# Reordering of the entry phase: input and weight loads, the ScalarE and VectorE weight-split and routing schedules, the rotation-table doublings, and the PE filler matmuls

A Trainium2 kernel in raw Bass, reviewed for correctness before it was run.

## The reference

~~~python
import numpy as np
import jax
import jax.numpy as jnp
def _softmax(x, axis=-1):
    return jax.nn.softmax(x, axis=axis)
def _gelu(x):
    return jax.nn.gelu(x, approximate=True)
def _silu(x):
    return jax.nn.silu(x)
def _sigmoid(x):
    return jax.nn.sigmoid(x)
def _layernorm(x, axis=-1, eps=1e-05):
    m = jnp.mean(x, axis=axis, keepdims=True)
    v = jnp.var(x, axis=axis, keepdims=True)
    return (x - m) / jnp.sqrt(v + eps)
def _scatter_add(tgt, idx, src, axis=0):
    return tgt.at[idx].add(src)
def _segment_sum(src, seg, n):
    return jax.ops.segment_sum(src, seg, n)
kernel_name = 'mk_macaron_d1_jaxref_r4_7e7b45'
def setup_inputs(seed: int=0):
    np.random.seed(seed)
    _w = jnp.asarray
    def _L0_attn_setup():
        import jax, jax.numpy as jnp
        import numpy as np
        DT = 0.01
        DAMP_MIN = 0.0005
        BATCH, SEQ, D_IN, N_STATE = (16, 512, 256, 128)
        key = jax.random.key(seed)
        k1, k2, k3, k4, k5 = jax.random.split(key, 5)
        u = jax.random.normal(k1, (BATCH, SEQ, D_IN), jnp.float32)
        A_real = jnp.minimum(jax.random.normal(k2, (N_STATE,), jnp.float32) * 0.1 - DAMP_MIN, -DAMP_MIN)
        A_imag = jax.random.normal(k3, (N_STATE,), jnp.float32)
        B = jax.random.normal(k4, (N_STATE, D_IN), jnp.float32) * 0.02
        C = jax.random.normal(k5, (D_IN, N_STATE), jnp.float32) * 0.02
        return {'u': u, 'A_real': A_real, 'A_imag': A_imag, 'B': B, 'C': C}
    _L0_attn_in = _L0_attn_setup()
    def _L0_ffn_setup():
        import jax, jax.numpy as jnp
        import numpy as np
        B, S, D, E, F = (2, 512, 256, 8, 1024)
        key = jax.random.key(seed)
        ks = jax.random.split(key, 4)
        return {'hidden_states': jax.random.normal(ks[0], (B, S, D), dtype=jnp.float32), 'Wr': jax.random.normal(ks[1], (D, E), dtype=jnp.float32) * (1.0 / np.sqrt(D)), 'W1': jax.random.normal(ks[2], (E, D, F), dtype=jnp.float32) * (1.0 / np.sqrt(D)), 'b1': jnp.zeros((E, F), dtype=jnp.float32), 'W2': jax.random.normal(ks[3], (E, F, D), dtype=jnp.float32) * (1.0 / np.sqrt(F)), 'b2': jnp.zeros((E, D), dtype=jnp.float32)}
    _L0_ffn_in = _L0_ffn_setup()
    _d = {'L0_attn_u': _L0_attn_in['u'], 'L0_attn_A_real': _L0_attn_in['A_real'], 'L0_attn_A_imag': _L0_attn_in['A_imag'], 'L0_attn_B': _L0_attn_in['B'], 'L0_attn_C': _L0_attn_in['C'], 'L0_ffn_Wr': _L0_ffn_in['Wr'], 'L0_ffn_W1': _L0_ffn_in['W1'], 'L0_ffn_b1': _L0_ffn_in['b1'], 'L0_ffn_W2': _L0_ffn_in['W2'], 'L0_ffn_b2': _L0_ffn_in['b2']}
    _x0 = _d['L0_attn_u']
    _d['L0_attn_u'] = jax.random.normal(jax.random.fold_in(jax.random.key(seed), 1), (1, 4096, 256), dtype=_x0.dtype)
    del _x0
    return _d
def reference(L0_attn_u, L0_attn_A_real, L0_attn_A_imag, L0_attn_B, L0_attn_C, L0_ffn_Wr, L0_ffn_W1, L0_ffn_b1, L0_ffn_W2, L0_ffn_b2):
    def _L0_attn_ref(u, A_real, A_imag, B, C):
        import jax, jax.numpy as jnp
        import numpy as np
        DT = 0.01
        DAMP_MIN = 0.0005
        BATCH, SEQ, D_IN, N_STATE = (16, 512, 256, 128)
        dt = jnp.float32(DT)
        a = (A_real + 1j * A_imag).astype(jnp.complex64)
        denom = 1.0 - dt / 2 * a
        a_disc = (1.0 + dt / 2 * a) / denom
        B_disc = jnp.sqrt(dt) * B.astype(jnp.complex64) / denom[:, None]
        Bu = jnp.einsum('btd,nd->tbn', u, B_disc)
        def step(h, bu_t):
            h = a_disc * h + bu_t
            return (h, h)
        h0 = jnp.zeros((u.shape[0], a.shape[0]), jnp.complex64)
        _, hs = jax.lax.scan(step, h0, Bu)
        y = jnp.einsum('tbn,dn->btd', hs.real, C)
        return y
    def _L0_ffn_ref(hidden_states, Wr, W1, b1, W2, b2):
        import jax, jax.numpy as jnp
        import numpy as np
        B, S, D, E, F = (2, 512, 256, 8, 1024)
        b, s, d = hidden_states.shape
        e = Wr.shape[1]
        x = hidden_states.reshape(b * s, d)
        router_logits = x @ Wr
        router_probs = jax.nn.softmax(router_logits, axis=-1)
        expert_idx = jnp.argmax(router_probs, axis=-1)
        p_max = jnp.max(router_probs, axis=-1, keepdims=True)
        def expert_mlp(w1, bb1, w2, bb2):
            h = jax.nn.gelu(x @ w1 + bb1, approximate=False)
            return h @ w2 + bb2
        outs = jax.vmap(expert_mlp)(W1, b1, W2, b2)
        onehot = jax.nn.one_hot(expert_idx, e, dtype=x.dtype)
        next_states = jnp.einsum('te,etd->td', onehot, outs)
        out = p_max * next_states
        return out.reshape(b, s, d)
    x = L0_attn_u
    x = x + 0.5 * _L0_ffn_ref(_layernorm(x, axis=-1), L0_ffn_Wr, L0_ffn_W1, L0_ffn_b1, L0_ffn_W2, L0_ffn_b2)
    x = x + _L0_attn_ref(_layernorm(x, axis=-1), L0_attn_A_real, L0_attn_A_imag, L0_attn_B, L0_attn_C)
    x = x + 0.5 * _L0_ffn_ref(_layernorm(x, axis=-1), L0_ffn_Wr, L0_ffn_W1, L0_ffn_b1, L0_ffn_W2, L0_ffn_b2)
    return x
_drawn_inputs = setup_inputs
def setup_inputs(seed=0):
    import zlib
    import numpy as np
    out = dict(_drawn_inputs(seed))
    spreads = {'L0_ffn_b1': (0.0, 0.279), 'L0_ffn_b2': (0.0, 0.1)}
    factors = {}
    for name, (base, spread) in spreads.items():
        noise = np.random.default_rng([zlib.crc32(name.encode()), seed]).standard_normal(out[name].shape)
        drawn = base * np.exp(spread * noise) if base else spread * noise
        out[name] = jnp.asarray(drawn.astype(out[name].dtype))
    for name, factor in factors.items():
        out[name] = (out[name] * factor).astype(out[name].dtype)
    return out
~~~

## The kernel before

This version passed the check below.

Parts that the change does not touch are left out, as marked.

~~~python
import math
from contextlib import ExitStack
import concourse.bass as bass
from concourse import mybir
F32 = mybir.dt.float32
F16 = mybir.dt.float16
BF16 = mybir.dt.bfloat16
I32 = mybir.dt.int32
U32 = mybir.dt.uint32
U8 = mybir.dt.uint8
ALU = mybir.AluOpType
ACT = mybir.ActivationFunctionType
AX = mybir.AxisListType.X
ABSMAX = bass.bass_isa.ReduceOp.absmax
P = 128
T = 4096
D = 256
DC = D // P
E = 8
F = 1024
FC = F // P
N = 128
NJ = T // P
CH = 512
CT = CH // P
NC = T // CH
NT = NJ + E - 1
NTE = NT + NT % 2
STEP = P // E
PAIRS = 2
RW = D + 2
NB = E + 1
GR = 8
RING = 6
EPS = 1e-5
DT = 0.01
BIG = 8192.0
SX = 2.0 ** 10
TOP = 2.0 ** 14
HB = float(D)
EXPONENT = 0x7F800000
TINY = 1e-30
WE = DC * F
WB = 2 * WE * 2
LAG = 4
NW = 2 * E
# ... lines 47 to 53 left out
def macaron(nc, A):
    u, out = A["L0_attn_u"][0], A["out"][0]
    x1_dram = nc.dram_tensor("x_after_ffn1", [T, RW], F32, kind="Internal").ap()
    rec_dram = {ph: nc.dram_tensor(f"records_{ph}", [T, 4], F32, kind="Internal").ap() for ph in (1, 2)}
    x2_dram = nc.dram_tensor("x_after_ssm", [T, D], F32, kind="Internal").ap()
    ctx = ExitStack()
    with ctx:
        def sb(name, shape, dt=F32):
            return ctx.enter_context(nc.sbuf_tensor(name, shape, dt))
        def sem(name):
            return ctx.enter_context(nc.semaphore(name))
        ARENA = 15872
# ... lines 66 to 106 left out
        eid = sb("eid", [P, NT], I32)
        def view(at, *shape, dt=F32):
            size = 1
            for s in shape:
# ... lines 111 to 163 left out
        banks = ctx.enter_context(nc.psum_tensor("banks", [P, 8 * 512], F32))
# ... lines 165 to 168 left out
        xload = [sem(f"xload{c}") for c in range(NC)]
        wload = [sem(f"wload{t}") for t in range(NW)]
        iota_done = sem("iota_done")
        const_done = sem("const_done")
        par_t = sem("par_t")
        par_sb = sem("par_sb")
        dve_chain = sem("dve_chain")
        pool_chain = sem("pool_chain")
        rho_in = sem("rho_in")
        rho_out = sem("rho_out")
        ext_t = sem("ext_t")
        a_stats = sem("a_stats")
        a_nb = sem("a_nb")
        a_t = sem("a_t")
        a_xt = sem("a_xt")
        a_lg = sem("a_lg")
        a_ve = sem("a_ve")
        w_sum = sem("w_sum")
        w_sc = sem("w_sc")
        w_hi = sem("w_hi")
        w_lo = sem("w_lo")
        g_in = sem("g_in")
        owners = sem("owners")
        g_t = sem("g_t")
        g_max = sem("g_max")
        g_all = sem("g_all")
        inv_done = sem("inv_done")
        S = {}
# ... lines 197 to 205 left out
        s_stored = [sem(f"s_stored{k}") for k in range(2)]
        W1 = A["L0_ffn_W1"].rearrange("e (c p) f -> e p c f", p=P)
        W2 = A["L0_ffn_W2"].rearrange("e (c p) d -> e p c d", p=P)
        u_chunks = u.rearrange("(n i p) d -> n p i d", p=P, i=CT)
        x1_chunks = x1_dram.rearrange("(n i p) d -> n p i d", p=P, i=CT)
        x2_chunks = x2_dram.rearrange("(n i p) d -> n p i d", p=P, i=CT)
        def width(q):
            return P if q < NJ else STEP * (NT - q)
        def in_slot(k):
            return len(range(k, NT, RING))
        def weight_parts(e, which):
            a = big[:, (2 * e + which) * WB:(2 * e + which + 1) * WB].bitcast(F16)
            if which == 0:
                a = a.rearrange("p (h w) -> p h w", h=2)
            else:
                a = a.rearrange("p (f h d) -> p h f d", f=FC, h=2)
            return a[:, 0], a[:, 1]
        def raw(e, which):
            a = big[:, (2 * e + which + LAG) * WB:(2 * e + which + LAG + 1) * WB].bitcast(F32)
            return a if which == 0 else a.rearrange("p (f d) -> p f d", f=FC)
        braw = view(14336, D)
        craw = view(14592, DC, N)
        b1raw = view(14848, P)[0:E * FC]
        araw = sb("araw", [P, 2])
        NPAR = 6
        BATCHES = ((0, 1), (1, 3), (3, 5), (5, NC))
        block = ctx.enter_context(nc.Block())
        @block.sync
        def _(sp):
            def load_x(c):
                sp.dma_start(xall[:, c], u_chunks[c]).then_inc(xload[c], 16)
            load_x(0)
            sp.dma_start(wr[:], A["L0_ffn_Wr"].rearrange("(c p) e -> p c e", p=P)).then_inc(par_in, 16)
            sp.dma_start(araw[:, 0:1], A["L0_attn_A_real"].unsqueeze(1)).then_inc(par_in, 16)
            sp.dma_start(araw[:, 1:2], A["L0_attn_A_imag"].unsqueeze(1)).then_inc(par_in, 16)
            sp.dma_start(braw, A["L0_attn_B"]).then_inc(par_in, 16)
            sp.dma_start(craw, A["L0_attn_C"].rearrange("(c p) n -> p c n", p=P)).then_inc(par_in, 16)
            sp.dma_start(b1raw, A["L0_ffn_b1"].rearrange("e (c p) -> (e c) p", p=P)).then_inc(par_in, 16)
            for c in (1, 2):
                load_x(c)
            for e in range(E):
                for c in {1: (3, 4, 5), 2: (6, 7)}.get(e, ()):
                    load_x(c)
                if e >= E - 2:
                    sp.wait_ge(a_t, (e - E + 3) * NC // 2)
                    sp.wait_ge(a_stats, (e - E + 3) * NC // 2)
                for which, W in enumerate((W1, W2)):
                    at = (2 * e + which + LAG) * WB
                    sp.dma_start(big[:, at:at + WB].bitcast(F32).rearrange("p (c f) -> p c f", c=W.shape[2]), W[e]) \
                        .then_inc(wload[2 * e + which], 16)
            def load_b2(ph):
                if ph == 1:
                    sp.wait_ge(S[ph]["sorted_sb"], 1)
                    sp.wait_ge(w_lo, 2 * (E - 2) + 2)
                else:
                    sp.wait_ge(s_stored[0], 16 * (NC // 2))
                    sp.wait_ge(s_sq, NC // 2)
                sp.dma_start(b2b, A["L0_ffn_b2"].rearrange("e d -> (e d)").partition_broadcast(P)) \
                    .then_inc(S[ph]["b2in"], 16)
            def store_records(ph):
                sp.wait_ge(S[ph]["rec_ready"], 1)
                sp.dma_start(rec_dram[ph].rearrange("(p j) k -> p j k", p=P), records[:]).then_inc(S[ph]["rec_stored"], 16)
            store_records(1)
            load_b2(1)
            for k in range(RING):
                sp.wait_ge(S[1]["scat"][k], 16 * in_slot(k))
            for c in range(NC):
                sp.dma_start(xs[:, c * CT:(c + 1) * CT, :], x1_chunks[c]).then_inc(s_load[c], 16)
            for c in range(NC):
                sp.wait_ge(s_x2, c + 1)
                sp.dma_start(x2_chunks[c], xs[:, c * CT:(c + 1) * CT, 0:D]).then_inc(s_stored[2 * c // NC], 16)
                if c == NC - 2:
                    load_b2(2)
            store_records(2)
            for k in range(RING):
                sp.wait_ge(S[2]["scat"][k], 16 * in_slot(k))
        @block.gpsimd
        def _(pool):
# ... lines 284 to 288 left out
            pool.iota(token_i[:], [[P, NJ]], base=-(T // 2), channel_multiplier=1).then_inc(iota_done, 1)
            pool.wait_ge(rho_in, 1)
            pool.tensor_tensor(ev[:, 13:14], ev[:, 12:13], mhalf[:, 0:1], ALU.pow).then_inc(rho_out, 1)
            pool.wait_ge(a_ve, 1)
            chain.link(pool.tensor_tensor(rstd, xve, mhalf[:], ALU.pow))
            pool.tensor_tensor(shift, xneg, rstd, ALU.mult).then_inc(a_nb, 1)
            def tile_slots(ph):
                pool.wait_ge(S[ph]["slots"], 2)
# ... lines 297 to 352 left out
            for c in range(NC - 1):
# ... lines 354 to 356 left out
                pool.tensor_tensor(ev[:, 20:21], zi, sl, ALU.mult)
                pool.tensor_tensor(ev[:, 21:22], zr, sl, ALU.mult).then_inc(s_prod, 1)
                pool.wait_ge(s_prod, c + 1)
                pool.tensor_tensor(state[:, 0:1], ev[:, 18:19], ev[:, 20:21], ALU.add)
                pool.tensor_tensor(state[:, 1:2], ev[:, 19:20], ev[:, 21:22], ALU.subtract).then_inc(s_state, 1)
                if c == 0:
                    inverse_deviations(len(BATCHES) - 1)
# ... lines 364 to 373 left out
        def _(act):
            def turned_x(c):
                act.wait_ge(a_t, c + 1)
                if c >= 2:
                    act.wait_ge(a_lg, c - 1)
                for d in range(DC):
                    last = act.copy(xt[c % 2][:, d, :], bank[2 * (c % 2) + d][:])
                last.then_inc(a_xt, 1)
            def row_sums(e, which):
                act.wait_ge(wload[2 * e + which], 16)
                src = raw(e, which)
                to = dump if which == 0 else dump.rearrange("p (f d) -> p f d", f=FC)
                n = 2 * e + which
                if n:
                    act.wait_ge(w_sum, n)
                act.activation(to, src, ACT.Abs, accum_out=wsum[:, n:n + 1]).then_inc(w_sum, 1)
            def high_part(e, which):
                hi, lo = weight_parts(e, which)
                n = 2 * e + which
                act.wait_ge(w_sc, e + 1)
                if e >= 2:
                    act.wait_ge(w_lo, n - LAG + 1)
                act.activation(hi, raw(e, which), ACT.Copy, scale=wscale[:, n:n + 1]).then_inc(w_hi, 1)
            def odds(ph):
                act.wait_ge(S[ph]["diff"], 1)
                act.activation(rt[1], rt[0], ACT.Exp, bias=ln2[:, 0:1]).then_inc(S[ph]["exps"], 1)
            turned_x(0)
            turned_x(1)
            row_sums(0, 0)
            turned_x(2)
            row_sums(0, 1)
            turned_x(3)
            high_part(0, 0)
            high_part(0, 1)
            turned_x(4)
            row_sums(1, 0)
            row_sums(1, 1)
            turned_x(5)
            high_part(1, 0)
            row_sums(2, 0)
            turned_x(6)
            high_part(1, 1)
            row_sums(2, 1)
            turned_x(7)
            for e in range(2, E):
                high_part(e, 0)
                if e + 1 < E:
                    row_sums(e + 1, 0)
                    row_sums(e + 1, 1)
                high_part(e, 1)
                if e == 3:
                    odds(1)
            def ffn(ph):
                s = S[ph]
                act.activation(spare[:], mhalf[:, 0:1], ACT.Gelu)
                def norm(q):
                    if q >= 2:
                        act.wait_ge(s["turned"], q - 1)
                    act.wait_ge(s["gath"][q % RING], q // RING * 32 + 32)
                    w = width(q)
                    act.activation(xng[q % 2][0:w], xg[q % RING][0:w], ACT.Identity, bias=recf[0:w, q % RING, 0:1],
                                   scale=recf[0:w, q % RING, 1:2]).then_inc(s["xn"], 1)
                experts = {}
                def high_x(q):
# ... lines 438 to 442 left out
                    if q >= 2:
                        act.wait_ge(s["xt"], q - 1)
                        act.wait_ge(s["m1"], q * 2 - 2)
                    src = bank[6 + q % 2][:, 0:DC * P].rearrange("p (c t) -> p c t", c=DC)[:, :, 0:width(q)]
                    act.activation(xts[q % 2][:, 0, :, 0:width(q)], src, ACT.Copy, scale=xscale[:, bass.ds(e, 1)]).then_inc(s["xt_hi"], 1)
                norm(0)
                high_x(0)
# ... lines 450 to 452 left out
                for q in range(NT):
                    e = experts[q]
                    for half in range(2):
                        act.wait_ge(s["m1"], q * 2 + half + 1)
                        if half == 0 and q >= 2:
                            act.wait_ge(s["hsplit"], q * 2 - 2)
# ... lines 459 to 513 left out
        def _(dve):
# ... lines 515 to 518 left out
            link(dve.tensor_copy(part[:], part_i[:]))
            dve.tensor_scalar(ident[:], iota_r[:], part[:], None, ALU.is_equal).then_inc(const_done, 1)
            dve.tensor_scalar(onesf, iota_r[:], part[:], -1.0, ALU.is_lt, ALU.mult)
            link(dve.tensor_scalar(gbc, iota_r[:], part[:], BIG, ALU.is_equal, ALU.mult))
            link(dve.tensor_tensor(earlier[:], onesf, gbc, ALU.add))
            dve.memset(ones[:], 1.0)
            dve.memset(onesf, 1.0).then_inc(const_done, 1)
            dve.memset(one[:], 1.0)
            dve.memset(ln2[:], math.log(2.0))
            dve.tensor_scalar(rev[:], iota_r[:, 0:E], -1.0, float(E), ALU.mult, ALU.add)
            dve.tensor_copy(iota_h[:], iota_r[:])
            dve.tensor_copy(nmean[:], token_i[:])
            link(dve.memset(records[:, :, 3], 0.0))
            dve.tensor_copy(token_h[:, 0:NJ // 2, :], nmean[:, 0:NJ // 2].unsqueeze(2).to_broadcast([P, NJ // 2, PAIRS]))
            dve.tensor_scalar(token_h[:, NJ // 2:NJ, :],
                              nmean[:, NJ // 2:NJ].unsqueeze(2).to_broadcast([P, NJ // 2, PAIRS]), 1.0, None, ALU.add)
            dve.memset(wrc[:, :, E], 1.0 / D)
            def entry_stats(c):
                dve.wait_ge(xload[c], 16)
                for i in range(CT):
                    last = dve.bn_stats(xstat[:, c * CT + i, :], xall[:, c, i, :])
                last.then_inc(a_stats, 1)
                dve.wait_ge(a_stats, c + 1)
                for i in range(CT):
                    last = dve.bn_aggr(xmv[:, c * CT + i, :], xstat[:, c * CT + i, :])
                return last
            def weight_scales(e):
                two = slice(2 * e, 2 * e + 2)
                dve.wait_ge(w_sum, 2 * e + 2)
                link(dve.tensor_scalar(wsum[:, two], wsum[:, two], TINY, 1.0 / TOP, ALU.max, ALU.mult))
                link(dve.tensor_scalar(wmag[:, two].bitcast(I32), wsum[:, two].bitcast(I32), EXPONENT, None,
                                       ALU.bitwise_and))
                dve.reciprocal(wscale[:, two], wmag[:, two]).then_inc(w_sc, 1)
            def low_part(e, which):
                hi, lo = weight_parts(e, which)
                n = 2 * e + which
                dve.wait_ge(w_hi, n + 1)
                dve.scalar_tensor_tensor(lo, raw(e, which), wscale[:, n:n + 1], hi, ALU.mult, ALU.subtract) \
                    .then_inc(w_lo, 1)
            entry_stats(0)
            dve.wait_ge(par_t, 1)
            for c in range(DC):
                dve.scalar_tensor_tensor(wrc[:, c, 0:E], bank[5][:, E * FC:E * FC + E], -1.0 / D, wr[:, c, :], ALU.mult,
                                         ALU.add).then_inc(par_sb, 1)
            link(dve.tensor_copy(b1t[:], bank[5][:, 0:E * FC]))
            link(dve.tensor_reduce(bound[:, NW:NW + E], b1t[:].rearrange("p (e c) -> p e c", c=FC), AX, ALU.max,
                                   apply_absolute_value=True))
            dve.tensor_copy(bt[:], bank[4][:, 0:DC * N].rearrange("p (c n) -> p c n", c=DC))
            dve.tensor_copy(ct[:, 0:D], bank[4][:, DC * N:DC * N + D]).then_inc(par_sb, 1)
            entry_stats(1)
            dve.wait_ge(ext_t, 1)
            dve.tensor_copy(ct[:, D:D + NB], bank[7][:, 0:NB])
            entry_stats(2)
            col = lambda k: ev[:, k:k + 1]
            link(dve.tensor_scalar(ev[:, 0:2], araw[:], DT / 2, None, ALU.mult))
            dve.tensor_scalar(col(2), col(0), -1.0, 1.0, ALU.mult, ALU.add)
            dve.tensor_scalar(col(3), col(0), 1.0, None, ALU.add)
            link(dve.tensor_tensor(col(4), col(1), col(1), ALU.mult))
            dve.scalar_tensor_tensor(col(5), col(2), col(2), col(4), ALU.mult, ALU.add)
            link(dve.scalar_tensor_tensor(col(6), col(3), col(2), col(4), ALU.mult, ALU.subtract))
            dve.reciprocal(col(7), col(5))
            link(dve.tensor_tensor(col(8), col(2), col(3), ALU.add))
            link(dve.tensor_tensor(col(9), col(8), col(1), ALU.mult))
            dve.tensor_tensor(col(10), col(6), col(7), ALU.mult)
            link(dve.tensor_tensor(col(11), col(9), col(7), ALU.mult))
            dve.tensor_scalar(col(14), col(2), col(7), DT ** 0.5, ALU.mult, ALU.mult)
            dve.tensor_scalar(col(15), col(1), col(7), DT ** 0.5, ALU.mult, ALU.mult)
            link(dve.tensor_tensor(col(16), col(10), col(10), ALU.mult))
            dve.scalar_tensor_tensor(col(12), col(11), col(11), col(16), ALU.mult, ALU.add).then_inc(rho_in, 1)
            dve.wait_ge(rho_in, 1)
            dve.wait_ge(rho_out, 1)
            dve.tensor_tensor(rho[:], col(12), col(13), ALU.mult)
            dve.tensor_scalar(turn[:, 0, 0:1], col(10), col(13), None, ALU.mult)
            link(dve.tensor_scalar(turn[:, 1, 0:1], col(11), col(13), None, ALU.mult))
            def double(n):
                c0, s0 = turn[:, 0, 0:n], turn[:, 1, 0:n]
                cn, sn = turn[:, 0, n - 1:n], turn[:, 1, n - 1:n]
                dve.tensor_scalar(back[:, 0, 0:n], s0, sn, None, ALU.mult)
                link(dve.tensor_scalar(back[:, 1, 0:n], c0, sn, None, ALU.mult))
                dve.scalar_tensor_tensor(turn[:, 0, n:2 * n], c0, cn, back[:, 0, 0:n], ALU.mult, ALU.subtract)
                link(dve.scalar_tensor_tensor(turn[:, 1, n:2 * n], s0, cn, back[:, 1, 0:n], ALU.mult, ALU.add))
            def readout(part):
                col_a, col_b, how = (0, 1, ALU.subtract) if part == 0 else (1, 0, ALU.add)
                tmp = aa[:, part, :]
                link(dve.tensor_scalar(tmp, turn[:, col_b, :], col(15), None, ALU.mult))
                link(dve.scalar_tensor_tensor(back[:, part, :], turn[:, col_a, :], col(14), tmp, ALU.mult, how))
            def bounds_up():
                dve.wait_ge(g_t, 1)
                link(dve.tensor_reduce(gtop[0:NW + E, :], bank[7][0:NW + E, 0:P], AX, ALU.max))
                dve.tensor_scalar(gbc[0:NW + E, :], onesf[0:NW + E, :], gtop[0:NW + E, :], None, ALU.mult) \
                    .then_inc(g_max, 1)
            def product_scales():
                of = lambda t, k: t[:, 0:NW].rearrange("p (e k) -> p k e", k=2)[:, k, :]
                dve.wait_ge(g_all, 1)
                link(dve.tensor_copy(gall[:], bank[7][:, 256:256 + NW + E]))
                dve.tensor_scalar(inv1[:], of(gall, 0), 1.0 / SX, None, ALU.mult)
                link(dve.scalar_tensor_tensor(hpow[:], of(gall, 0), 2 * HB * TOP, gall[:, NW:NW + E], ALU.mult, ALU.add))
                link(dve.tensor_scalar(hpow[:].bitcast(I32), hpow[:].bitcast(I32), EXPONENT, None, ALU.bitwise_and))
                link(dve.scalar_tensor_tensor(inv2[:], of(gall, 1), 1.0 / TOP, hpow[:], ALU.mult, ALU.mult))
# ... lines 618 to 631 left out
            def route_choose(ph):
# ... lines 633 to 637 left out
                dve.tensor_tensor(je(onehot), rev[:].unsqueeze(1).to_broadcast([P, NJ, E]), over_e(first),
                                  ALU.is_equal).then_inc(s["onehot"], 1)
                dve.tensor_tensor(je(rt[0]), logits[:], over_e(top), ALU.subtract).then_inc(s["top"], 1)
            def route_odds(ph):
                s = S[ph]
                dve.wait_ge(s["top"], 1)
                dve.wait_ge(a_nb if ph == 1 else s_nb2, 1 if ph == 1 else 3)
                dve.tensor_tensor(je(rt[0]), je(rt[0]), over_e(rstd), ALU.mult).then_inc(s["diff"], 1)
            def route_count(ph):
# ... lines 647 to 692 left out
            def route_rows(ph, g):
                of = slice(GR * g, GR * g + GR)
                dve.tensor_tensor(
# ... lines 696 to 698 left out
                    .then_inc(S[ph]["row"], 1)
            def route_owners(ph):
                ntc = view(12288, NT, E)
                link(dve.tensor_tensor(ntc, vid[:, 0:NT].unsqueeze(2).to_broadcast([P, NT, E]),
# ... lines 703 to 705 left out
                dve.tensor_scalar(eid[:], eidf, float(E - 1), None, ALU.min).then_inc(owners, 1)
            def route_weigh(ph):
                s = S[ph]
                dve.wait_ge(s["exps"], 1)
                link(dve.tensor_reduce(halfp, je(rt[1]), AX, ALU.add))
                dve.reciprocal(halfp, halfp).then_inc(s["rec_ready"], 1)
            def route_sorted(ph):
                s = S[ph]
# ... lines 714 to 726 left out
            def ffn(ph):
# ... lines 728 to 738 left out
                def split_h(q):
# ... lines 740 to 742 left out
                    for half in range(2):
                        f = slice(4 * half, 4 * half + 4)
                        dve.wait_ge(s["gelu"], q * 2 + half + 1)
                        of = slice(0, width(q))
                        dve.tensor_scalar(hs[q % 2][:, 0, f, of], hb[q % 2][:, f, of], sc, None, ALU.mult) \
                            .then_inc(s["h_hi"], 1)
                        dve.wait_ge(s["h_hi"], q * 2 + half + 1)
                        dve.scalar_tensor_tensor(hs[q % 2][:, 1, f, of], hb[q % 2][:, f, of], sc,
                                                 hs[q % 2][:, 0, f, of], ALU.mult, ALU.subtract).then_inc(s["hsplit"], 1)
                def result(q):
                    e = experts[q]
# ... lines 754 to 756 left out
                    if q >= 2:
                        dve.wait_ge(s["scat"][(q - 2) % RING], (q - 2) // RING * 16 + 16)
                    w = width(q)
                    o, acc = og[q % 2][0:w, 0:D], bank[4 + q % 2][0:w, 0:D]
                    i2 = inv2[0:w, bass.ds(e, 1)]
# ... lines 762 to 768 left out
                        last = dve.bn_aggr(og[q % 2][0:w, D:D + 2], stats[0:w, q % 2, :])
                    last.then_inc(s["o"], 1)
                split_x(0)
                split_x(1)
                split_h(0)
                for q in range(NT):
                    if q + 2 < NT:
                        split_x(q + 2)
                    if q + 1 < NT:
                        split_h(q + 1)
                    result(q)
                    if ph == 1:
                        if NT - 11 <= q < NT - 2:
                            double(1 << (q - NT + 11))
                if ph == 1:
                    dve.memset(state[:], 0.0)
                    readout(0)
                    readout(1)
            entry_stats(3)
            weight_scales(0)
            low_part(0, 0)
            low_part(0, 1)
            entry_stats(4)
            entry_stats(5)
            weight_scales(1)
            entry_stats(6)
            link(entry_stats(7))
            dve.tensor_scalar(xneg, xmv[:, :, 0], -1.0, None, ALU.mult)
            dve.tensor_scalar(xve, xmv[:, :, 1], EPS, None, ALU.add).then_inc(a_ve, 1)
            low_part(1, 0)
            low_part(1, 1)
            weight_scales(2)
            dve.wait_ge(a_lg, NC)
            link(dve.tensor_copy(logits[:], bank[6][:, 0:NJ * E].rearrange("p (j e) -> p j e", e=E)))
            route_choose(1)
            route_odds(1)
            low_part(2, 0)
            weight_scales(3)
            low_part(2, 1)
            route_count(1)
            low_part(3, 0)
            weight_scales(4)
            low_part(3, 1)
            route_places(1)
            route_tiles(1)
            low_part(4, 0)
            weight_scales(5)
            for g in range(NJ // GR):
                route_rows(1, g)
            low_part(4, 1)
            route_weigh(1)
            low_part(5, 0)
            weight_scales(6)
            low_part(5, 1)
            route_owners(1)
            route_sorted(1)
            low_part(6, 0)
            weight_scales(7)
            dve.wait_ge(w_sc, E)
            dve.sem_inc(g_in, 1)
            low_part(6, 1)
            bounds_up()
            low_part(7, 0)
            product_scales()
            low_part(7, 1)
            ffn(1)
            both = lambda a: a.unsqueeze(1).to_broadcast([P, 2, CH])
            def logits_of(c):
                of = slice(c * CT, (c + 1) * CT)
                if c + 1 < NC:
                    dve.wait_ge(s_y, c + 1)
                    scores, from_x, mean = ybanks[:, :, D:D + E], ybanks[:, :, D + NB:D + NB + E], ybanks[:, :, D + E]
                else:
                    dve.wait_ge(s_ext, 1)
                    ext, from_x = (bank[2][:, 64 * k:64 * k + 4 * w].rearrange("p (i e) -> p i e", e=w)
                                   for k, w in ((0, NB), (1, E)))
                    scores, mean = ext[:, :, 0:E], ext[:, :, E]
                dve.scalar_tensor_tensor(nmean[:, of], mean, -1.0, xs[:, of, D], ALU.mult, ALU.subtract).then_inc(s_nm, 1)
                dve.wait_ge(s_nb, 2 * sum(first <= c for first, last in BATCHES))
                link(dve.tensor_tensor(lpart[:], from_x, sd[:, of].unsqueeze(2).to_broadcast([P, CT, E]), ALU.mult))
                dve.tensor_tensor(logits[:, of, :], lpart[:], scores, ALU.add).then_inc(s_lg, 1)
            def add_y(c):
                dve.wait_ge(s_y, c + 1)
# ... lines 852 to 861 left out
            for c in range(NC):
                dve.wait_ge(s_g, c + 1)
                if c >= 1:
                    dve.wait_ge(s_state, c)
                dve.tensor_tensor(zz, turn[:], both(bank[2]), ALU.mult).then_inc(s_mod, 1)
                dve.wait_ge(s_mod, c + 1)
                for part_of in range(2):
# ... lines 869 to 891 left out
            route_rows(2, 3)
            route_weigh(2)
            route_sorted(2)
            route_owners(2)
            ffn(2)
        @block.tensor
        def _(pe):
            pe.wait_ge(const_done, 2)
            pe.wait_ge(par_in, 16 * NPAR)
            for c in range(DC):
                pe.transpose(bank[4][:, c * N:(c + 1) * N], braw[:, c * P:(c + 1) * P], ident[:])
                pe.transpose(bank[4][:, DC * N + c * P:DC * N + (c + 1) * P], craw[:, c, :], ident[:])
            pe.transpose(bank[5][:, 0:E * FC], b1raw, ident[0:E * FC, 0:E * FC])
            for c in range(DC):
                last = pe.matmul(bank[5][:, E * FC:E * FC + E], onesf, wr[:, c, :], start=(c == 0), stop=(c == DC - 1))
            last.then_inc(par_t, 1)
            def turn_rows(src, to, done):
                for d in range(DC):
                    for i in range(CT):
                        last = pe.transpose(to[d][:, i * P:(i + 1) * P], src[:, i, d * P:(d + 1) * P], ident[:])
                last.then_inc(done, 1)
            def idle(times, to, width=P):
                for _ in range(times):
                    pe.matmul(to[:, 0:width], ident[:], iota_r[:] if width == P else turn[:, 0, 0:width], start=True, stop=True)
            def entry_turn(c):
                pe.wait_ge(xload[c], 16)
                if c >= 2:
                    pe.wait_ge(a_xt, c - 1)
                turn_rows(xall[:, c], bank[2 * (c % 2):2 * (c % 2) + 2], a_t)
            entry_turn(0)
            for c in range(NC):
                if c + 1 < NC:
                    entry_turn(c + 1)
                if c == 0:
                    pe.wait_ge(par_sb, DC)
                    for d in range(DC):
                        last = pe.matmul(bank[7][:, 0:NB], craw[:, d, :], wrc[:, d, :], start=(d == 0), stop=(d == DC - 1))
                    last.then_inc(ext_t, 1)
                pe.wait_ge(a_xt, c + 1)
                for i in range(CT):
                    at = (c * CT + i) * E
                    for d in range(DC):
                        last = pe.matmul(bank[6][:, at:at + E], xt[c % 2][:, d, i * P:(i + 1) * P], wrc[:, d, 0:E],
                                         start=(d == 0), stop=(d == DC - 1))
                last.then_inc(a_lg, 1)
            def largest_bounds():
                pe.wait_ge(g_in, 1)
                pe.transpose(bank[7][0:NW + E, 0:P], bound[:], ident[:]).then_inc(g_t, 1)
                pe.wait_ge(g_max, 1)
                pe.matmul(bank[7][:, 256:256 + NW + E], gbc[0:NW + E, :], ident[0:NW + E, 0:NW + E], start=True,
                          stop=True).then_inc(g_all, 1)
            def route(ph):
                s = S[ph]
                onehot = rt[3][:, 0:E * NJ // 2].bitcast(BF16)
                pe.wait_ge(s["onehot"], 1)
                if ph == 1:
                    pe.wait_ge(par_sb, 1 + DC)
                by_expert = onehot.rearrange("p (j e) -> p e j", e=E)
                counted = [bank[0][:, 256 * k:256 * k + 256].rearrange("p (e j) -> p e j", e=E) for k in range(2)]
                pe.matmul(counted[0], earlier[:], by_expert, start=True, stop=True)
                pe.matmul(counted[1], ones[:], by_expert, start=True, stop=True).then_inc(s["counts"], 1)
                if ph == 2:
                    idle(18, bank[2])
# ... lines 955 to 962 left out
            def ffn(ph):
# ... lines 964 to 975 left out
                def product1(q, w, meanwhile=None):
                    pe.wait_ge(s["xt"], q + 1)
                    n_cols = width(q)
                    for half in range(2):
                        acc = bank[2 * (q % 2) + half]
                        if q >= 2:
                            pe.wait_ge(s["gelu"], q * 2 - 3 + half)
                        blocks = [[big[:, bass.ds(w + 2 * (wpart * WE + d * F + f * P), 2 * P)].bitcast(F16)
                                   for wpart in range(2) for d in range(DC)] for f in range(4 * half, 4 * half + 4)]
# ... lines 985 to 997 left out
                def product2(q, w):
# ... lines 999 to 1002 left out
                    for half in range(2):
                        pe.wait_ge(s["hsplit"], q * 2 + half + 1)
                        fs = range(4 * half, 4 * half + 4)
                        parts = [[big[:, bass.ds(w + (WB + (2 * f + h) * 2 * D), 2 * D)].bitcast(F16) for h in range(2)] for f in fs]
# ... lines 1007 to 1017 left out
                if ph == 1:
                    pe.wait_ge(w_lo, NW)
                if ph == 1:
                    turn_tile(1)
# ... lines 1022 to 1053 left out
            def out_of_states(c):
# ... lines 1055 to 1061 left out
                for i in range(CT):
                    to = bank[2][:, 64 + i * E:64 + (i + 1) * E] if last_one else ybanks[:, i, D + NB:D + NB + E]
                    for d in range(DC):
                        last = pe.matmul(to, uts[c % 2][:, d, i * P:(i + 1) * P], wrc[:, d, 0:E],
                                         start=(d == 0), stop=(d == DC - 1))
                last.then_inc(s_lx, 1)
                if last_one:
                    pe.wait_ge(s_lg, c)
                    pe.wait_ge(s_x2, c)
                    for i in range(CT):
                        pe.matmul(ybanks[:, i, 0:D], ident[:], xs[:, c * CT + i, 0:D], start=True, stop=False)
                pe.wait_ge(s_hr, c + 1)
                if last_one:
                    for i in range(CT):
                        last = pe.matmul(bank[2][:, i * NB:(i + 1) * NB], hr[c % 2][:, i * P:(i + 1) * P], ct[:, D:D + NB],
                                         start=True, stop=True)
                    last.then_inc(s_ext, 1)
                width = D if last_one else D + NB
                for i in range(CT):
                    last = pe.matmul(ybanks[:, i, 0:width], hr[c % 2][:, i * P:(i + 1) * P], ct[:, 0:width],
                                     start=not last_one, stop=True)
                last.then_inc(s_y, 1)
            idle(12, bank[2], CH)
            turn_chunk(0)
            into_states(0)
            turn_chunk(1)
            for c in range(NC):
                if c + 1 < NC:
                    into_states(c + 1)
                if c + 2 < NC:
                    turn_chunk(c + 2)
                out_of_states(c)
            route(2)
            ffn(2)
INPUTS = ("L0_attn_u L0_attn_A_real L0_attn_A_imag L0_attn_B L0_attn_C L0_ffn_Wr L0_ffn_W1 L0_ffn_b1 L0_ffn_W2 "
          "L0_ffn_b2").split()
def kernel(**inputs):
# ... lines 1099 to 1103 left out
    aps = {name: nc.dram_tensor(name, a.shape, F32, kind="ExternalInput").ap() for name, a in arrays.items()}
    aps["out"] = nc.dram_tensor("out", (1, T, D), F32, kind="ExternalOutput").ap()
    macaron(nc, aps)
    return run_bass_kernel_spmd(nc, [arrays], core_ids=[0]).results[0]["out"]
~~~

## The change

The change interleaves the loads of `x` with the first expert weights. The ScalarE row sums and high parts and the VectorE statistics, scales, low parts and routing steps are regrouped so that each engine finds its next input ready. Parameter preparation runs first on VectorE, and the moments of `x` get their own semaphore, `a_moments`. Six doublings of the rotation table move to tiles 8 to 13 of the first FFN and the three largest move behind its loop, so the PE filler matmuls no longer read `turn`.

~~~diff
--- before.py
+++ after.py
@@ -177,8 +177,9 @@
         rho_in = sem("rho_in")
         rho_out = sem("rho_out")
         ext_t = sem("ext_t")
         a_stats = sem("a_stats")
+        a_moments = sem("a_moments")
         a_nb = sem("a_nb")
         a_t = sem("a_t")
         a_xt = sem("a_xt")
         a_lg = sem("a_lg")
@@ -233,27 +234,40 @@
         @block.sync
         def _(sp):
             def load_x(c):
                 sp.dma_start(xall[:, c], u_chunks[c]).then_inc(xload[c], 16)
-            load_x(0)
             sp.dma_start(wr[:], A["L0_ffn_Wr"].rearrange("(c p) e -> p c e", p=P)).then_inc(par_in, 16)
             sp.dma_start(araw[:, 0:1], A["L0_attn_A_real"].unsqueeze(1)).then_inc(par_in, 16)
             sp.dma_start(araw[:, 1:2], A["L0_attn_A_imag"].unsqueeze(1)).then_inc(par_in, 16)
             sp.dma_start(braw, A["L0_attn_B"]).then_inc(par_in, 16)
             sp.dma_start(craw, A["L0_attn_C"].rearrange("(c p) n -> p c n", p=P)).then_inc(par_in, 16)
             sp.dma_start(b1raw, A["L0_ffn_b1"].rearrange("e (c p) -> (e c) p", p=P)).then_inc(par_in, 16)
-            for c in (1, 2):
-                load_x(c)
-            for e in range(E):
-                for c in {1: (3, 4, 5), 2: (6, 7)}.get(e, ()):
-                    load_x(c)
-                if e >= E - 2:
-                    sp.wait_ge(a_t, (e - E + 3) * NC // 2)
-                    sp.wait_ge(a_stats, (e - E + 3) * NC // 2)
-                for which, W in enumerate((W1, W2)):
-                    at = (2 * e + which + LAG) * WB
-                    sp.dma_start(big[:, at:at + WB].bitcast(F32).rearrange("p (c f) -> p c f", c=W.shape[2]), W[e]) \
-                        .then_inc(wload[2 * e + which], 16)
+            def load_weights(n):
+                if n >= NW - LAG and n % 2 == 0:
+                    half = (n - NW + LAG) // 2 + 1
+                    sp.wait_ge(a_t, half * NC // 2)
+                    sp.wait_ge(a_stats, half * NC // 2)
+                e, which = n // 2, n % 2
+                W = (W1, W2)[which]
+                at = (n + LAG) * WB
+                sp.dma_start(big[:, at:at + WB].bitcast(F32).rearrange("p (c f) -> p c f", c=W.shape[2]), W[e]) \
+                    .then_inc(wload[n], 16)
+            load_x(0)
+            load_x(1)
+            load_x(2)
+            load_weights(0)
+            load_weights(1)
+            load_x(3)
+            load_weights(2)
+            load_x(4)
+            load_x(5)
+            load_weights(3)
+            load_weights(4)
+            load_weights(5)
+            load_x(6)
+            load_x(7)
+            for n in range(6, NW):
+                load_weights(n)
             def load_b2(ph):
                 if ph == 1:
                     sp.wait_ge(S[ph]["sorted_sb"], 1)
                     sp.wait_ge(w_lo, 2 * (E - 2) + 2)
@@ -399,31 +413,46 @@
                 act.activation(rt[1], rt[0], ACT.Exp, bias=ln2[:, 0:1]).then_inc(S[ph]["exps"], 1)
             turned_x(0)
             turned_x(1)
             row_sums(0, 0)
+            row_sums(0, 1)
             turned_x(2)
-            row_sums(0, 1)
+            high_part(0, 0)
+            row_sums(1, 0)
             turned_x(3)
-            high_part(0, 0)
             high_part(0, 1)
+            row_sums(1, 1)
             turned_x(4)
-            row_sums(1, 0)
-            row_sums(1, 1)
+            row_sums(2, 0)
+            high_part(1, 0)
             turned_x(5)
-            high_part(1, 0)
-            row_sums(2, 0)
+            row_sums(2, 1)
+            high_part(1, 1)
             turned_x(6)
-            high_part(1, 1)
-            row_sums(2, 1)
+            high_part(2, 0)
             turned_x(7)
-            for e in range(2, E):
-                high_part(e, 0)
-                if e + 1 < E:
-                    row_sums(e + 1, 0)
-                    row_sums(e + 1, 1)
-                high_part(e, 1)
-                if e == 3:
-                    odds(1)
+            high_part(2, 1)
+            row_sums(3, 0)
+            row_sums(3, 1)
+            row_sums(4, 0)
+            high_part(3, 0)
+            odds(1)
+            row_sums(4, 1)
+            row_sums(5, 0)
+            high_part(3, 1)
+            row_sums(5, 1)
+            high_part(4, 0)
+            row_sums(6, 0)
+            row_sums(6, 1)
+            high_part(4, 1)
+            row_sums(7, 0)
+            high_part(5, 0)
+            row_sums(7, 1)
+            high_part(5, 1)
+            high_part(6, 0)
+            high_part(6, 1)
+            high_part(7, 0)
+            high_part(7, 1)
             def ffn(ph):
                 s = S[ph]
                 act.activation(spare[:], mhalf[:, 0:1], ACT.Gelu)
                 def norm(q):
@@ -540,9 +569,9 @@
                 last.then_inc(a_stats, 1)
                 dve.wait_ge(a_stats, c + 1)
                 for i in range(CT):
                     last = dve.bn_aggr(xmv[:, c * CT + i, :], xstat[:, c * CT + i, :])
-                return last
+                last.then_inc(a_moments, 1)
             def weight_scales(e):
                 two = slice(2 * e, 2 * e + 2)
                 dve.wait_ge(w_sum, 2 * e + 2)
                 link(dve.tensor_scalar(wsum[:, two], wsum[:, two], TINY, 1.0 / TOP, ALU.max, ALU.mult))
@@ -554,43 +583,43 @@
                 n = 2 * e + which
                 dve.wait_ge(w_hi, n + 1)
                 dve.scalar_tensor_tensor(lo, raw(e, which), wscale[:, n:n + 1], hi, ALU.mult, ALU.subtract) \
                     .then_inc(w_lo, 1)
-            entry_stats(0)
-            dve.wait_ge(par_t, 1)
-            for c in range(DC):
-                dve.scalar_tensor_tensor(wrc[:, c, 0:E], bank[5][:, E * FC:E * FC + E], -1.0 / D, wr[:, c, :], ALU.mult,
-                                         ALU.add).then_inc(par_sb, 1)
-            link(dve.tensor_copy(b1t[:], bank[5][:, 0:E * FC]))
-            link(dve.tensor_reduce(bound[:, NW:NW + E], b1t[:].rearrange("p (e c) -> p e c", c=FC), AX, ALU.max,
-                                   apply_absolute_value=True))
-            dve.tensor_copy(bt[:], bank[4][:, 0:DC * N].rearrange("p (c n) -> p c n", c=DC))
-            dve.tensor_copy(ct[:, 0:D], bank[4][:, DC * N:DC * N + D]).then_inc(par_sb, 1)
-            entry_stats(1)
-            dve.wait_ge(ext_t, 1)
-            dve.tensor_copy(ct[:, D:D + NB], bank[7][:, 0:NB])
-            entry_stats(2)
+            def parameters():
+                dve.wait_ge(par_t, 1)
+                for c in range(DC):
+                    dve.scalar_tensor_tensor(wrc[:, c, 0:E], bank[5][:, E * FC:E * FC + E], -1.0 / D, wr[:, c, :], ALU.mult,
+                                             ALU.add).then_inc(par_sb, 1)
+                link(dve.tensor_copy(b1t[:], bank[5][:, 0:E * FC]))
+                link(dve.tensor_reduce(bound[:, NW:NW + E], b1t[:].rearrange("p (e c) -> p e c", c=FC), AX, ALU.max,
+                                       apply_absolute_value=True))
+                dve.tensor_copy(bt[:], bank[4][:, 0:DC * N].rearrange("p (c n) -> p c n", c=DC))
+                dve.tensor_copy(ct[:, 0:D], bank[4][:, DC * N:DC * N + D]).then_inc(par_sb, 1)
+            def readout_of_x():
+                dve.wait_ge(ext_t, 1)
+                dve.tensor_copy(ct[:, D:D + NB], bank[7][:, 0:NB])
             col = lambda k: ev[:, k:k + 1]
-            link(dve.tensor_scalar(ev[:, 0:2], araw[:], DT / 2, None, ALU.mult))
-            dve.tensor_scalar(col(2), col(0), -1.0, 1.0, ALU.mult, ALU.add)
-            dve.tensor_scalar(col(3), col(0), 1.0, None, ALU.add)
-            link(dve.tensor_tensor(col(4), col(1), col(1), ALU.mult))
-            dve.scalar_tensor_tensor(col(5), col(2), col(2), col(4), ALU.mult, ALU.add)
-            link(dve.scalar_tensor_tensor(col(6), col(3), col(2), col(4), ALU.mult, ALU.subtract))
-            dve.reciprocal(col(7), col(5))
-            link(dve.tensor_tensor(col(8), col(2), col(3), ALU.add))
-            link(dve.tensor_tensor(col(9), col(8), col(1), ALU.mult))
-            dve.tensor_tensor(col(10), col(6), col(7), ALU.mult)
-            link(dve.tensor_tensor(col(11), col(9), col(7), ALU.mult))
-            dve.tensor_scalar(col(14), col(2), col(7), DT ** 0.5, ALU.mult, ALU.mult)
-            dve.tensor_scalar(col(15), col(1), col(7), DT ** 0.5, ALU.mult, ALU.mult)
-            link(dve.tensor_tensor(col(16), col(10), col(10), ALU.mult))
-            dve.scalar_tensor_tensor(col(12), col(11), col(11), col(16), ALU.mult, ALU.add).then_inc(rho_in, 1)
-            dve.wait_ge(rho_in, 1)
-            dve.wait_ge(rho_out, 1)
-            dve.tensor_tensor(rho[:], col(12), col(13), ALU.mult)
-            dve.tensor_scalar(turn[:, 0, 0:1], col(10), col(13), None, ALU.mult)
-            link(dve.tensor_scalar(turn[:, 1, 0:1], col(11), col(13), None, ALU.mult))
+            def rotation():
+                link(dve.tensor_scalar(ev[:, 0:2], araw[:], DT / 2, None, ALU.mult))
+                dve.tensor_scalar(col(2), col(0), -1.0, 1.0, ALU.mult, ALU.add)
+                dve.tensor_scalar(col(3), col(0), 1.0, None, ALU.add)
+                link(dve.tensor_tensor(col(4), col(1), col(1), ALU.mult))
+                dve.scalar_tensor_tensor(col(5), col(2), col(2), col(4), ALU.mult, ALU.add)
+                link(dve.scalar_tensor_tensor(col(6), col(3), col(2), col(4), ALU.mult, ALU.subtract))
+                dve.reciprocal(col(7), col(5))
+                link(dve.tensor_tensor(col(8), col(2), col(3), ALU.add))
+                link(dve.tensor_tensor(col(9), col(8), col(1), ALU.mult))
+                dve.tensor_tensor(col(10), col(6), col(7), ALU.mult)
+                link(dve.tensor_tensor(col(11), col(9), col(7), ALU.mult))
+                dve.tensor_scalar(col(14), col(2), col(7), DT ** 0.5, ALU.mult, ALU.mult)
+                dve.tensor_scalar(col(15), col(1), col(7), DT ** 0.5, ALU.mult, ALU.mult)
+                link(dve.tensor_tensor(col(16), col(10), col(10), ALU.mult))
+                dve.scalar_tensor_tensor(col(12), col(11), col(11), col(16), ALU.mult, ALU.add).then_inc(rho_in, 1)
+                dve.wait_ge(rho_in, 1)
+                dve.wait_ge(rho_out, 1)
+                dve.tensor_tensor(rho[:], col(12), col(13), ALU.mult)
+                dve.tensor_scalar(turn[:, 0, 0:1], col(10), col(13), None, ALU.mult)
+                link(dve.tensor_scalar(turn[:, 1, 0:1], col(11), col(13), None, ALU.mult))
             def double(n):
                 c0, s0 = turn[:, 0, 0:n], turn[:, 1, 0:n]
                 cn, sn = turn[:, 0, n - 1:n], turn[:, 1, n - 1:n]
                 dve.tensor_scalar(back[:, 0, 0:n], s0, sn, None, ALU.mult)
@@ -777,60 +806,73 @@
                     if q + 1 < NT:
                         split_h(q + 1)
                     result(q)
                     if ph == 1:
-                        if NT - 11 <= q < NT - 2:
-                            double(1 << (q - NT + 11))
+                        if 8 <= q < 14:
+                            double(1 << (q - 8))
                 if ph == 1:
+                    for n in (CH // 8, CH // 4, CH // 2):
+                        double(n)
                     dve.memset(state[:], 0.0)
                     readout(0)
                     readout(1)
-            entry_stats(3)
+            def inputs_of_norm():
+                dve.wait_ge(a_moments, NC)
+                dve.tensor_scalar(xneg, xmv[:, :, 0], -1.0, None, ALU.mult)
+                dve.tensor_scalar(xve, xmv[:, :, 1], EPS, None, ALU.add).then_inc(a_ve, 1)
+            def scores_of_x():
+                dve.wait_ge(a_lg, NC)
+                link(dve.tensor_copy(logits[:], bank[6][:, 0:NJ * E].rearrange("p (j e) -> p j e", e=E)))
+            parameters()
+            entry_stats(0)
+            entry_stats(1)
+            rotation()
+            entry_stats(2)
+            readout_of_x()
             weight_scales(0)
             low_part(0, 0)
+            entry_stats(3)
+            entry_stats(4)
             low_part(0, 1)
-            entry_stats(4)
+            weight_scales(1)
             entry_stats(5)
-            weight_scales(1)
             entry_stats(6)
-            link(entry_stats(7))
-            dve.tensor_scalar(xneg, xmv[:, :, 0], -1.0, None, ALU.mult)
-            dve.tensor_scalar(xve, xmv[:, :, 1], EPS, None, ALU.add).then_inc(a_ve, 1)
             low_part(1, 0)
+            weight_scales(2)
+            entry_stats(7)
+            inputs_of_norm()
             low_part(1, 1)
-            weight_scales(2)
-            dve.wait_ge(a_lg, NC)
-            link(dve.tensor_copy(logits[:], bank[6][:, 0:NJ * E].rearrange("p (j e) -> p j e", e=E)))
+            low_part(2, 0)
+            low_part(2, 1)
+            scores_of_x()
             route_choose(1)
+            weight_scales(3)
             route_odds(1)
-            low_part(2, 0)
-            weight_scales(3)
-            low_part(2, 1)
             route_count(1)
+            weight_scales(4)
             low_part(3, 0)
-            weight_scales(4)
             low_part(3, 1)
+            route_weigh(1)
             route_places(1)
             route_tiles(1)
             low_part(4, 0)
             weight_scales(5)
+            route_owners(1)
+            weight_scales(6)
             for g in range(NJ // GR):
                 route_rows(1, g)
             low_part(4, 1)
-            route_weigh(1)
             low_part(5, 0)
-            weight_scales(6)
-            low_part(5, 1)
-            route_owners(1)
             route_sorted(1)
-            low_part(6, 0)
             weight_scales(7)
             dve.wait_ge(w_sc, E)
             dve.sem_inc(g_in, 1)
+            low_part(5, 1)
+            bounds_up()
+            low_part(6, 0)
+            product_scales()
             low_part(6, 1)
-            bounds_up()
             low_part(7, 0)
-            product_scales()
             low_part(7, 1)
             ffn(1)
             both = lambda a: a.unsqueeze(1).to_broadcast([P, 2, CH])
             def logits_of(c):
@@ -909,11 +951,11 @@
                 for d in range(DC):
                     for i in range(CT):
                         last = pe.transpose(to[d][:, i * P:(i + 1) * P], src[:, i, d * P:(d + 1) * P], ident[:])
                 last.then_inc(done, 1)
-            def idle(times, to, width=P):
+            def idle(times, to):
                 for _ in range(times):
-                    pe.matmul(to[:, 0:width], ident[:], iota_r[:] if width == P else turn[:, 0, 0:width], start=True, stop=True)
+                    pe.matmul(to[:, 0:P], ident[:], iota_r[:], start=True, stop=True)
             def entry_turn(c):
                 pe.wait_ge(xload[c], 16)
                 if c >= 2:
                     pe.wait_ge(a_xt, c - 1)
@@ -1080,9 +1122,9 @@
                 for i in range(CT):
                     last = pe.matmul(ybanks[:, i, 0:width], hr[c % 2][:, i * P:(i + 1) * P], ct[:, 0:width],
                                      start=not last_one, stop=True)
                 last.then_inc(s_y, 1)
-            idle(12, bank[2], CH)
+            idle(48, bank[2])
             turn_chunk(0)
             into_states(0)
             turn_chunk(1)
             for c in range(NC):
~~~

## The check

The check is the build for the chip, then a run in the instruction-level simulator with its race detector on. The run must end, and the outputs must be finite and agree with the reference within bounds. The ways it can end:

A. it passes
B. a data race: two accesses to the same memory (SBUF, PSUM or DRAM) that nothing orders, a PSUM bank conflict among them
C. a semaphore race: a wait that different increments can meet, or an increment or clear that is not ordered with a wait and can change what the wait sees
D. deadlock or hang: instructions wait on each other for ever, whether the build finds the cycle, the simulator stops, or the run times out
E. NaN or inf turns up in an output or on the way
F. wrong values: finite, but they differ from the reference by more than the check allows
G. a read of memory that was never written or still holds another tile's data, or an access out of bounds
H. the build refuses the kernel: no space, an operand or instruction that the hardware rules do not allow, or a check of the builder such as low-precision accumulation
I. the chip stops the program with an error

## The review, before the run

**Weight slots.** Raw weight n sits in slot n+4 and its split form in slot n, so high part n overwrites raw n-4. `act.wait_ge(w_lo, n - LAG + 1)` is sound only if low parts are issued in order of n. The new VectorE list still runs (0,0), (0,1), … (7,1) without a swap. On ScalarE the row sums run n = 0..15 and the high parts 0..15, and each row sum precedes its high part. The `wload` wait inside `row_sums` therefore covers `high_part`, and `w_hi` carries it on to `low_part`. `wscale` reaches `low_part` through `w_sc` and then `w_hi`.

**Loads over x.** `load_weights` waits at n = 12 (half = 1, count 4) and n = 14 (half = 2, count 8). These are the old counts on `a_t` and `a_stats`. All x chunks are issued before n = 6, and each load has its own semaphore.

**Deadlock trace.**
- `parameters()` needs only `par_t`. The PE then finds `par_sb` ≥ 2 and raises `ext_t` before VectorE reaches `readout_of_x`.
- `weight_scales(0)` needs `w_sum` 2, raised after `turned_x(1)`.
- `low_part(0, 0)` needs `w_hi` 1, raised after `turned_x(2)`.
- `weight_scales(2)` needs `w_sum` 6, raised before `turned_x(6)`. ScalarE then needs `w_sc` 3 and `w_lo` 1 for `high_part(2, 0)`; both are available.
- `high_part(3, 0)` needs `w_sc` 4. VectorE gives it after `route_choose(1)`, which needs `a_lg` 8; `turned_x(7)` is already past.
- `odds(1)` needs `diff`, raised before `weight_scales(4)`. That one needs `w_sum` 10, raised just after `odds`.
- `weight_scales(6)` needs `w_sum` 14, raised before `high_part(4, 1)`.
- `weight_scales(7)` needs `w_sum` 16, raised after `high_part(5, 0)`. That waits for `w_sc` 6 and `w_lo` 7, both already given.

No cycle appears.

**Statistics.** `link(entry_stats(7))` is replaced by `dve.wait_ge(a_moments, NC)`. There are eight increments, one on the last `bn_aggr` of each chunk, so `xmv` is complete before `xneg` and `xve`.

**Parameters.** `araw` and `wr` are ordered through `par_in` → PE → `par_t`, and `rotation` runs after `parameters`. Column E of `wrc` is memset earlier on the same engine, so the `par_sb` increments cover it.

**Records.** `route_weigh(1)` now raises `rec_ready` earlier. Pool's `rstd` and `shift` were already waited for through `a_nb` in `route_odds`, and the pad column is set at the start. The store therefore reads finished data.

**Routing scratch.** `route_owners(1)` now precedes `route_rows` and writes `ntc = view(12288, NT, E)`, an arena alias whose neighbours are not shown. This place deserves the least trust.
- The buffer that `route_rows` writes and the PE reads cannot overlap `ntc`. The old order had no wait between those reads and this write.
- `rt[1]` is dead because `route_weigh` still comes first, and ScalarE's read of `rt[0]` is ordered by `exps`.
- An input of `route_rows` that only VectorE touches would be harmed by an overlap; nothing shown says that one exists.
- The tile bounds that `route_owners` needs are covered by the links in `weight_scales(5)`.

**Bounds and scales.** `g_in` still follows `wait_ge(w_sc, E)`. `bounds_up` and `product_scales` only move earlier, and the PE's `w_lo` ≥ 16 wait still follows them. A hidden consumer that used them as a proxy for a finished low part would break; none is visible.

**Doublings.** q = 8..13 gives n = 1..32 and the tail gives 64, 128, 256, so nine doublings fill 512 columns. Each ends in a `link`, and the readouts come after. `idle` no longer reads `turn`, which closes the hazard the late doublings would open. It uses `ident` and `iota_r`, as `idle(18, bank[2])` already did, and bank 2 is rewritten by a started matmul.

**Numerics.** No arithmetic changes.

Chances: A 0.70, B 0.11, C 0.02, D 0.05, E 0.01, F 0.05, G 0.02, H 0.03, I 0.01.

Forecast: A

## The result

The version passed the check. It also gave the right result on a Trainium2 chip.

## Which parts matter

Each of these was run through the same check:

- the change without its part at lines 244 to 425 (from `for c in (1, 2):`) of the kernel before: deadlocked ("DeadlockException: Deadlock detected! / simulate(): machine quiescent with 68 timeline(s) still parked — deadlock: /   core 0 I-1137: parked on SemWait { wait: SyncWait { sync_type: semaphore, id: 137, ant_name: Some("a_t"), wait_mode: sem_ge_imm, wait_value: Some(1), wait_reg: None }, receive_overhead_ns: 8 }")

## Why

**The one part-run.** It put back the kernel-before text from `for c in (1, 2):` to line 425. That covers the load order and the ScalarE order. The deletion of the earlier `load_x(0)`, which stands before the `sp.dma_start(wr[:], ...)` line, lies outside that part and stayed. The changed version issues `load_x(0)` after the parameter loads, inside the part, so without it no line loads chunk 0.

In code order, `turned_x(0)` is the first ScalarE step shown, and it waits with `act.wait_ge(a_t, c + 1)`, that is for 1. The increment it needs comes from `entry_turn(0)` on the PE, which first does `pe.wait_ge(xload[c], 16)`. SyncE, which should have raised `xload[0]`, has no such load left. The parked wait in the message, `a_t` with value 1, fits this. The PE's own parked wait is not printed, so that middle step is read from the code. The run shows that deletion and re-insertion belong together. It does not test the new ScalarE order, because it held the old one and stopped before the first transpose of `x`.

**Weight slots.** Raw weight n lies in slot n+4, where, for n up to 11, high part n+4 later writes. `act.wait_ge(w_lo, n - LAG + 1)` makes high part n wait for low part n-4, provided that low parts are issued in order of n. The new VectorE list keeps that order, and ScalarE keeps its row sums and high parts in order too. Swapping low parts 10 and 11 would let `w_lo` reach 11, the count that `high_part(7, 0)` waits for, while raw weight 10 was still unread (not run).

**ScalarE against VectorE.** One close crossing is expert 7. `weight_scales(7)` needs `w_sum` 16, which `row_sums(7, 1)` raises after `high_part(5, 0)`. That high part needs `w_sc` 6 and `w_lo` 7. VectorE raises both earlier, in `weight_scales(5)` and `low_part(3, 0)`. Placing both `weight_scales(5)` and `weight_scales(6)` behind `weight_scales(7)` would have made each engine wait for the other: `w_sc` would stay at 5, with ScalarE at `high_part(5, 0)` and VectorE at `low_part(5, 0)` (not run). Moving `weight_scales(5)` alone would not deadlock there: `weight_scales(6)` would bring `w_sc` to 6, and `high_part(5, 0)` would pass its wait before its scale was written (not run).

**Loads over x.** Weights 12 to 15 occupy slots 16 to 19. `load_weights` waits for 4 on `a_t` and `a_stats` at n = 12 and for 8 at n = 14, as before. All eight chunks and weights 0 to 11 are issued before the first of these waits. The row sums placed before `turned_x(7)` need weights 0 to 5 only, so SyncE cannot starve them.

**Moments.** `entry_stats` now ends with `last.then_inc(a_moments, 1)`, and `inputs_of_norm` waits for `NC`, which is 8. One increment per chunk over eight chunks meets it.

**Rotation table.** Tiles q = 8 to 13 double n = 1 to 32, and the tail doubles 64, 128 and 256. These nine steps fill 512 columns before `readout`. The last PE product waits for `hsplit`, which VectorE raises before the tail doublings. As far as the printed lines show, a filler matmul still reading `turn` would then have been unordered with them. The new `idle` reads only `ident` and `iota_r`, which closes this. A run with the old `idle` is not shown.

**Routing scratch.** `route_owners(1)` now writes `ntc` before `route_rows` runs. Neighbouring views are not fully visible, so the code shown does not settle the aliasing. The passing outputs show that any overlap did no harm in this run.

What stays open is which of the reordered steps the pass depends on, since no other part was removed alone.

## On a chip

A simulator pass leaves open whether the orderings hold under the chip's own timing; for example, the Trainium skill's VectorE page reports that a same-engine read right after a write can be stale on trn2 without a semaphore. Here the version also gave the right result on a Trainium2 chip, which supports the orderings but does not prove every one of them.

## The review in hindsight

The forecast was right. The deciding step was the trace that began "`parameters()` needs only `par_t`" and carried the counts of `w_sum`, `w_sc`, `w_hi` and `w_lo` through both new schedules to "No cycle appears." The slot argument, "sound only if low parts are issued in order of n", named the property on which the buffer reuse rests and then checked it against the new list.

The trace has one gap. It starts at `parameters()` and never follows the first link, from `load_x(0)` through `xload[0]` and `entry_turn(0)` to `turned_x(0)`. The sentence "All x chunks are issued before n = 6" covers it only in passing, although `load_x(0)` was one of the moved lines. The part-run that deadlocked broke exactly there.

The doubt about `ntc` in `route_owners` was fairly placed, since the neighbouring views lie in omitted lines. The run shows that it did no harm.

## What to carry to other kernels

When loads are moved within a queue, check that every semaphore waited on still has its load: the part-run deadlocked with one deletion kept and its re-insertion removed. When two engines' schedules are regrouped, write down the count that each wait needs and find the line on the other engine that raises it, in code order. A run with a part left out mixes old lines with new ones, so see which deletions stayed behind before reading it as evidence about the new order.
